# A change to a kernel

A Trainium2 kernel in Tile for eight cores. Each change is traced through the code before it is run; then its result is given, and at the end why.

## The inputs

From the reference program:

~~~python
kernel_name = 'mk_adj_ffn_d1_adj_r2_e0c368'
~~~

The reference program's inputs, by name, type and shape, before any split over the cores:

~~~text
x: bfloat16 [128, 64, 128]
adj: bfloat16 [64, 64]
L0_gnn_W1: bfloat16 [256, 128]
L0_gnn_b1: bfloat16 [256]
L0_gnn_g1: bfloat16 [256]
L0_gnn_be1: bfloat16 [256]
L0_gnn_W2: bfloat16 [128, 256]
L0_gnn_b2: bfloat16 [128]
L0_gnn_g2: bfloat16 [128]
L0_gnn_be2: bfloat16 [128]
L0_ffn_router_w: bfloat16 [8, 128]
L0_ffn_w1: bfloat16 [8, 341, 128]
L0_ffn_w2: bfloat16 [8, 128, 341]
L0_ffn_w3: bfloat16 [8, 341, 128]
~~~

## The kernel

This version passes the check below.

~~~python
import concourse.bass as bass
import concourse.tile as tile
from concourse import mybir
from concourse.libnrt import PhysicalAddress, fabric_of
from concourse.replica_groups import get_dma_mask_from_physical, logical_to_physical_core_id
BF = mybir.dt.bfloat16
F32 = mybir.dt.float32
AF = mybir.ActivationFunctionType
ALU = mybir.AluOpType
AX = mybir.AxisListType
ET = mybir.EngineType
EPS = 1e-5
TOK = 1024
NT = 8
E, H, C = 8, 341, 128
T, Q = 11, 31
NG = 2
KP = 124
NCH = NG * T
LAG = 7
def input_shard_spec():
    return {"x": (("core_a", "core_b", "hbm"), None, None)}
def kernel(tc, ins, outs):
    nc = tc.nc
    with (
        tc.sbuf_pool(name="const", bufs=1) as cp,
        tc.sbuf_pool(name="act", bufs=4) as wp,
        tc.psum_pool(name="ps", bufs=1) as pp,
        tc.manual_schedule(engines={ET.PE, ET.Activation, ET.DVE, ET.Pool, ET.SP}),
    ):
        body(tc, nc, ins, outs[0], cp, wp, pp)
def body(tc, nc, ins, out, cp, wp, pp):
    V, S, G, PE = nc.vector, nc.scalar, nc.gpsimd, nc.tensor
    group = [list(range(8))]
    def sb(shape, dt, name, pool=cp, **kw):
        return pool.tile(shape, dt, name=name, **kw)
    def psum(name, tag, dt):
        return pp.tile([128, 512 if dt is F32 else 1024], dt, name=name, tag=tag, bufs={"g": 6, "w": 1, "d": 1}[tag])
    def psg(name, dt=F32):
        return psum(name, "g", dt)
    def psw(name, dt=F32):
        return psum(name, "w", dt)
    def psd(name, dt=F32):
        return psum(name, "d", dt)
    x_tok = sb([128, NT, C], BF, "x_tok")
    a2 = sb([128, 64], BF, "a2")
    xr = ins["x"].rearrange("b n c -> (b n) c").rearrange("(t p) c -> p t c", p=128)
    w1n = sb([128, 2, 128], BF, "w1n")
    w2n = sb([128, 256], BF, "w2n")
    rwn = sb([8, 128], BF, "rwn")
    bn = sb([128, 6], BF, "bn")
    nat = {nm: sb([KP, NG, T * C], BF, nm + "nat") for nm in ("w1", "w3")}
    nat["w2"] = sb([C, E, H], BF, "w2nat")
    rank = nc.sync.partition_id()
    nc.sync.dma_start(out=x_tok[:, 0:4, :], in_=xr[:, 0:4, :])
    S.dma_start(out=a2[0:64, :], in_=ins["adj"][:, :])
    S.dma_start(out=a2[64:128, :], in_=ins["adj"][:, :])
    nc.sync.dma_start(out=x_tok[:, 4:8, :], in_=xr[:, 4:8, :])
    nc.sync.dma_start(out=w1n[:], in_=ins["L0_gnn_W1"].rearrange("(j p) c -> p j c", p=128))
    nc.sync.dma_start(out=w2n[:], in_=ins["L0_gnn_W2"][:, :])
    nc.sync.dma_start(out=rwn[:], in_=ins["L0_ffn_router_w"][:, :])
    for nm in ("w1", "w3"):
        nc.sync.dma_start(
            out=nat[nm][:],
            in_=ins["L0_ffn_" + nm].rearrange("e h c -> (e h c)").rearrange("(g p f) -> p g f", g=NG, p=KP))
    nc.sync.dma_start(out=nat["w2"][:], in_=ins["L0_ffn_w2"].rearrange("e c h -> c e h"))
    epsc = sb([128, 1], F32, "epsc")
    V.memset(epsc[:], EPS)
    warm = sb([128, 1], F32, "warm")
    S.activation(warm[:], epsc[:], AF.Sqrt)
    ones_f = sb([128, 128], F32, "ones_f")
    id_f = sb([128, 128], F32, "id_f")
    a32 = sb([128, 128], F32, "a32")
    G.memset(ones_f[:], 1.0)
    G.affine_select(out=id_f[:], in_=ones_f[:], compare_op=ALU.is_equal, fill=0.0, base=0,
                    pattern=[[-1, 128]], channel_multiplier=1)
    G.memset(a32[:], 0.0)
    jmat = sb([128, 1], BF, "jmat")
    V.memset(jmat[:], 1.0 / C)
    ident = sb([128, 128], BF, "ident")
    V.tensor_copy(ident[:], id_f[:])
    offd = sb([128, 128], F32, "offd")
    V.tensor_scalar(offd[:], id_f[:], -1.0, 1.0, ALU.mult, ALU.add)
    cmat = sb([128, 128], BF, "cmat")
    V.tensor_scalar(cmat[:], id_f[:], -1.0 / C, None, ALU.add)
    for b in (slice(0, 64), slice(64, 128)):
        G.tensor_tensor(a32[b, b], a2[b, :], id_f[b, b], ALU.add)
    dg = psg("dg")
    PE.matmul(dg[:, 0:1], lhsT=a32[:], rhs=ones_f[:, 0:1], start=True, stop=True)
    st = sb([128, NT, 6], F32, "st")
    mv = sb([128, NT, 2], F32, "mv")
    rstd = sb([128, NT], F32, "rstd")
    nmr = sb([128, NT], F32, "nmr")
    xh = sb([128, NT, C], BF, "xh")
    def ln_stats(t):
        V.bn_stats(st[:, t, :], x_tok[:, t, :])
    def ln_aggr(t):
        V.bn_aggr(mv[:, t, :], st[:, t, :])
    def ln_sqrt(hf):
        sl = slice(4 * hf, 4 * hf + 4)
        S.activation(rstd[:, sl], mv[:, sl, 1], AF.Sqrt, bias=epsc[:, 0:1], scale=1.0)
    def ln_rec(hf):
        sl = slice(4 * hf, 4 * hf + 4)
        V.reciprocal(rstd[:, sl], rstd[:, sl])
        V.scalar_tensor_tensor(nmr[:, sl], mv[:, sl, 0], -1.0, rstd[:, sl], ALU.mult, ALU.mult)
    def ln_apply(t, eng):
        if eng is S:
            S.activation(xh[:, t, :], x_tok[:, t, :], AF.Identity, bias=nmr[:, t:t + 1], scale=rstd[:, t:t + 1])
        else:
            V.tensor_scalar(xh[:, t, :], x_tok[:, t, :], mv[:, t, 0:1], rstd[:, t:t + 1], ALU.subtract, ALU.mult)
    junk = sb([128, 128], F32, "junk")
    rsum = sb([128, 1], F32, "rsum")
    dinv = sb([128, 1], F32, "dinv")
    ahs = sb([128, 128], F32, "ahs")
    ahT = sb([128, 128], BF, "ahT")
    for t in range(4):
        ln_stats(t)
    for t in range(4):
        ln_aggr(t)
    ln_sqrt(0)
    ln_stats(4)
    ln_rec(0)
    ln_apply(2, S)
    ln_stats(5)
    V.scalar_tensor_tensor(junk[:], a32[:], 1.0, offd[:], ALU.mult, ALU.mult, accum_out=rsum[:])
    S.activation(dinv[:], dg[:, 0:1], AF.Sqrt, bias=rsum[:, 0:1], scale=1.0)
    ln_stats(6)
    ln_stats(7)
    V.reciprocal(dinv[:], dinv[:])
    G.tensor_scalar(ahs[:], a32[:], dinv[:, 0:1], None, ALU.mult)
    for t in range(4, 8):
        ln_aggr(t)
    ln_sqrt(1)
    ln_apply(3, S)
    ln_apply(0, V)
    ln_rec(1)
    ln_apply(1, V)
    ln_apply(4, V)
    ln_apply(6, S)
    G.dma_start(out=bn[:, 0:2], in_=ins["L0_gnn_g1"].rearrange("(j p) -> p j", p=128))
    G.dma_start(out=bn[:, 2:4], in_=ins["L0_gnn_be1"].rearrange("(j p) -> p j", p=128))
    G.dma_start(out=bn[:, 4:5], in_=ins["L0_gnn_g2"].rearrange("(j p) -> p j", p=128))
    G.dma_start(out=bn[:, 5:6], in_=ins["L0_gnn_be2"].rearrange("(j p) -> p j", p=128))
    sel = sb([32, 32, Q], BF, "sel")
    G.tensor_copy(sel[:], id_f[0:32, 0:32].unsqueeze(2).to_broadcast([32, 32, Q]))
    ahT_ps = psw("ahT_ps")
    wt_ps = psg("wt_ps", BF)
    xT_ps = psd("xT_ps", BF)
    for t in range(4):
        PE.transpose(xT_ps[:, t * 128:(t + 1) * 128], x_tok[:, t, :], ident[:])
    for j in range(2):
        PE.transpose(wt_ps[:, j * 128:(j + 1) * 128], w1n[:, j, :], ident[:])
    for j in range(2):
        PE.transpose(wt_ps[:, 256 + j * 128:256 + (j + 1) * 128], w2n[:, j * 128:(j + 1) * 128], ident[:])
    PE.transpose(ahT_ps[:, 0:128], ahs[:], id_f[:])
    V.tensor_scalar(ahT[:], ahT_ps[:, 0:128], dinv[:, 0:1], None, ALU.mult)
    ln_apply(5, V)
    ln_apply(7, S)
    for t in range(4, 8):
        PE.transpose(xT_ps[:, t * 128:(t + 1) * 128], x_tok[:, t, :], ident[:])
    PE.transpose(wt_ps[:, 512:520], rwn[:], ident[0:8, 0:8])
    w12T = sb([128, 520], BF, "w12T")
    aggT = sb([128, TOK], BF, "aggT")
    V.tensor_copy(w12T[:], wt_ps[:, 0:520])
    for hf in range(2):
        ag = psg(f"ag{hf}")
        for t in range(4):
            PE.matmul(ag[:, t * 128:(t + 1) * 128], lhsT=xh[:, hf * 4 + t, :], rhs=ahT[:], start=True, stop=True)
        S.copy(aggT[:, hf * 512:(hf + 1) * 512], ag[:])
    xT = sb([128, 2, 512], BF, "xT")
    def reorder(eng, dst, src, **kw):
        d = dst.rearrange("c (a b p) -> c a p b", a=2, b=2)
        s = src.rearrange("c (a p b) -> c a p b", a=2, b=2)
        if kw:
            eng.activation(d, s, AF.Identity, **kw)
        else:
            eng.copy(d, s)
    wT = {"w1": sb([128, NCH, KP], BF, "w1T"), "w3": sb([128, NCH, KP], BF, "w3T"), "w2": sb([KP, NCH, C], BF, "w2T")}
    def wtrans(nm, j0, ps):
        n = min(8, NCH - j0)
        w, rows = (C, KP) if nm == "w2" else (KP, 128)
        for i in range(n):
            g, t = divmod(j0 + i, T)
            if nm == "w2":
                PE.transpose(ps[0:KP, i * w:(i + 1) * w], w2p[:, j0 + i, :, :].rearrange("c e q -> c (e q)"), ident[:])
            else:
                PE.transpose(ps[:, i * w:(i + 1) * w], nat[nm][:, g, t * C:(t + 1) * C], ident[0:KP, 0:KP])
        def evac(eng, a=0, b=n):
            d = wT[nm][:, j0 + a:j0 + b, :].rearrange("p a b -> p (a b)")
            (S.copy if eng is S else V.tensor_copy)(d, ps[0:rows, a * w:b * w])
        return evac
    h_ps = [[None, None], [None, None]]
    st1 = sb([128, 2, 2, 6], F32, "st1")
    for nh in range(2):
        for j in range(2):
            p = psg(f"h{j}{nh}")
            PE.matmul(p[:], lhsT=w12T[:, j * 128:(j + 1) * 128], rhs=aggT[:, nh * 512:(nh + 1) * 512],
                      start=True, stop=True)
            V.bn_stats(st1[:, j, nh, :], p[:])
            h_ps[j][nh] = p
    def exchange(src, n, name):
        rcv = sb([128, 8, n], F32, name)
        with tc.collective(replica_groups=group, shared_outs=[rcv[:]], sems=1, stream=name) as cc:
            inc = cc.remote_dma_broadcast_einops(rcv[:], src, remote_sem=cc.sems[0], repeat="R p f -> S p R f")
            cc.wait_inc(cc.sems[0], inc, acquire=[rcv[:]])
        return rcv
    for hf in range(2):
        reorder(S, xT[:, hf, :], xT_ps[:, hf * 512:(hf + 1) * 512])
    wtrans("w1", 0, psg("tp0", BF))(S)
    wtrans("w1", 8, psw("tp1", BF))(S)
    ev = wtrans("w1", 16, psd("tp2", BF))
    r1 = exchange(st1[:].rearrange("p a b c -> p (a b c)"), 24, "bn1")
    ev(V)
    bnf = sb([128, 6], F32, "bnf")
    V.tensor_copy(bnf[:], bn[:])
    w2p = sb([C, NCH, 4, Q], BF, "w2p")
    for g in range(NG):
        G.tensor_copy(w2p[:, g * T:(g + 1) * T, :, :],
                      nat["w2"][:, 4 * g:4 * g + 4, :].rearrange("c e (q t) -> c t e q", t=T))
    mv1 = sb([128, 2, 2], F32, "mv1")
    s1 = sb([128, 2], F32, "s1")
    nm1 = sb([128, 1], F32, "nm1")
    sh1 = sb([128, 1], F32, "sh1")
    nsh1 = sb([128, 1], F32, "nsh1")
    for j in range(2):
        V.bn_aggr(mv1[:, j, :], r1[:, :, 12 * j:12 * j + 12])
    S.activation(s1[:], mv1[:, :, 1], AF.Sqrt, bias=epsc[:, 0:1], scale=1.0)
    V.tensor_scalar(nm1[:], mv1[:, 0, 0:1], -1.0, None, ALU.mult)
    V.reciprocal(s1[:], s1[:])
    V.tensor_tensor(s1[:], s1[:], bnf[:, 0:2], ALU.mult)
    V.scalar_tensor_tensor(nsh1[:], mv1[:, 1, 0:1], s1[:, 1:2], bnf[:, 3:4], ALU.mult, ALU.subtract)
    S.activation(sh1[:], nm1[:], AF.Identity, bias=bnf[:, 2:3], scale=s1[:, 0:1])
    u = sb([128, 2, TOK], BF, "u")
    for nh in range(2):
        sl = slice(nh * 512, (nh + 1) * 512)
        S.activation(u[:, 0, sl], h_ps[0][nh][:], AF.Relu, bias=sh1[:, 0:1], scale=s1[:, 0:1])
        V.tensor_scalar(u[:, 1, sl], h_ps[1][nh][:], s1[:, 1:2], nsh1[:, 0:1], ALU.mult, ALU.max)
    ob = sb([128, 2, 512], BF, "ob")
    st2 = sb([128, 2, 6], F32, "st2")
    mvl = sb([128, 2], F32, "mvl")
    nml = sb([128, 1], F32, "nml")
    o_ps = []
    for nh in range(2):
        p = psg(f"o{nh}")
        for j in range(2):
            PE.matmul(p[:], lhsT=w12T[:, 256 + j * 128:256 + (j + 1) * 128],
                      rhs=u[:, j, nh * 512:(nh + 1) * 512], start=(j == 0), stop=(j == 1))
        V.bn_stats(st2[:, nh, :], p[:])
        o_ps.append(p)
    xc = []
    for hf in range(2):
        p = psg(f"xc{hf}")
        PE.matmul(p[:], lhsT=cmat[:], rhs=xT[:, hf, :], start=True, stop=False)
        xc.append(p)
    r2 = exchange(st2[:].rearrange("p a b -> p (a b)"), 12, "bn2")
    V.bn_aggr(mvl[:], st2[:].rearrange("p a b -> p (a b)"))
    V.tensor_scalar(nml[:], mvl[:, 0:1], -1.0, None, ALU.mult)
    for nh in range(2):
        reorder(S, ob[:, nh, :], o_ps[nh][:], bias=nml[:, 0:1], scale=1.0)
    wtrans("w3", 0, psw("tp3", BF))(V)
    ev_w3_8 = wtrans("w3", 8, psd("tp4", BF))
    mv2 = sb([128, 2], F32, "mv2")
    s2 = sb([128, 1], F32, "s2")
    dm = sb([128, 1], F32, "dm")
    t2 = sb([128, 1], F32, "t2")
    t2b = sb([128, 1], BF, "t2b")
    cms = sb([128, 128], BF, "cms")
    ct2 = sb([128, 1], F32, "ct2")
    V.bn_aggr(mv2[:], r2[:].rearrange("p a b -> p (a b)"))
    S.activation(s2[:], mv2[:, 1:2], AF.Sqrt, bias=epsc[:, 0:1], scale=1.0)
    V.tensor_tensor(dm[:], mvl[:, 0:1], mv2[:, 0:1], ALU.subtract)
    V.reciprocal(s2[:], s2[:])
    V.tensor_tensor(s2[:], s2[:], bnf[:, 4:5], ALU.mult)
    V.tensor_scalar(cms[:], cmat[:], s2[:, 0:1], None, ALU.mult)
    V.scalar_tensor_tensor(t2b[:], dm[:], s2[:, 0:1], bnf[:, 5:6], ALU.mult, ALU.add)
    ct_ps = psg("ct_ps")
    PE.matmul(xc[0][:], lhsT=cms[:], rhs=ob[:, 0, :], start=False, stop=True)
    PE.matmul(ct_ps[:, 0:1], lhsT=cmat[:], rhs=t2b[:], start=True, stop=True)
    PE.matmul(xc[1][:], lhsT=cms[:], rhs=ob[:, 1, :], start=False, stop=True)
    V.tensor_copy(ct2[:], ct_ps[:, 0:1])
    ev_w3_8(V)
    wtrans("w3", 16, psw("tp5", BF))(V)
    sq = [sb([128, 512], BF, f"sq{hf}") for hf in range(2)]
    rs = sb([128, 8], F32, "rs")
    rb = sb([128, 8], BF, "rb")
    xhT = sb([128, 2, 512], BF, "xhT")
    rB = [None, None]
    vr = [None, None]
    def ln2_var(hf):
        S.activation(sq[hf][:], xc[hf][:], AF.Square, bias=ct2[:, 0:1], scale=1.0)
        vr[hf] = psg("vr0") if hf == 0 else psw("vr1")
        for t in range(4):
            PE.matmul(vr[hf][:, t:t + 1], lhsT=sq[hf][:, t * 128:(t + 1) * 128], rhs=jmat[:], start=True, stop=True)
    def ln2_sqrt(hf):
        sl = slice(4 * hf, 4 * hf + 4)
        S.activation(rs[:, sl], vr[hf][:, 0:4], AF.Sqrt, bias=epsc[:, 0:1], scale=1.0)
    def ln2_apply(hf):
        sl = slice(4 * hf, 4 * hf + 4)
        with nc.allow_low_precision("scale of a bf16 activation"):
            V.reciprocal(rb[:, sl], rs[:, sl])
        rB[hf] = psg("rB0") if hf == 0 else psd("rB1")
        for t in range(4):
            PE.matmul(rB[hf][:, t * 128:(t + 1) * 128], lhsT=rb[:, 4 * hf + t:4 * hf + t + 1].to_broadcast([128, 128]),
                      rhs=ident[:], start=True, stop=True)
    def ln2_out(hf):
        V.tensor_copy(rBs[:, hf, :], rB[hf][:])
        V.scalar_tensor_tensor(xhT[:, hf, :], xc[hf][:], ct2[:, 0:1], rBs[:, hf, :], ALU.add, ALU.mult)
    rBs = sb([128, 2, 512], BF, "rBs")
    ln2_var(0)
    ln2_sqrt(0)
    ln2_apply(0)
    ln2_var(1)
    ln2_sqrt(1)
    zb = sb([128, 1], F32, "zb")
    S.activation(zb[:], rs[:, 7:8], AF.Silu, scale=0.0)
    ln2_out(0)
    ln2_apply(1)
    ln2_out(1)
    lgs, m8, d, th, den, ex, mk, em = ([sb([128, 4, 8], F32, f"{n}{h}") for h in range(2)]
                                       for n in ("lgs", "m8", "d", "th", "den", "ex", "mk", "em"))
    gt = [sb([128, 4, 8], BF, f"gt{h}") for h in range(2)]
    z, s12 = ([sb([128, 4, 1], F32, f"{n}{h}") for h in range(2)] for n in ("z", "s12"))
    gtT = [sb([32, 128], BF, f"gtT{h}") for h in range(2)]
    gB = sb([KP, 2, NG, 512], BF, "gB")
    bc = lambda a: a.to_broadcast([128, 4, 8])
    def gates_logits(h):
        lg = psw(f"lg{h}")
        for t in range(4):
            PE.matmul(lg[:, t * 8:(t + 1) * 8], lhsT=xhT[:, h, t * 128:(t + 1) * 128],
                      rhs=w12T[:, 512:520], start=True, stop=True)
        return lg
    def gates_a(h, lg):
        V.tensor_copy(lgs[h][:], lg[:, 0:32].rearrange("p (t e) -> p t e", e=8))
        for t in range(4):
            V.max(m8[h][:, t, :], lgs[h][:, t, :])
        V.tensor_tensor(d[h][:], lgs[h][:], bc(m8[h][:, :, 0:1]), ALU.subtract)
        S.activation(th[h][:], d[h][:], AF.Tanh, bias=zb[:, 0:1], scale=0.5)
        V.tensor_tensor(mk[h][:], lgs[h][:], bc(m8[h][:, :, 1:2]), ALU.is_ge)
    def gates_b(h):
        V.tensor_scalar(den[h][:], th[h][:], -1.0, 1.0, ALU.mult, ALU.add)
        V.reciprocal(den[h][:], den[h][:])
        V.scalar_tensor_tensor(ex[h][:], th[h][:], 1.0, den[h][:], ALU.add, ALU.mult)
        V.tensor_tensor(em[h][:], ex[h][:], mk[h][:], ALU.mult)
        V.tensor_reduce(z[h][:, :, 0], ex[h][:], AX.X, ALU.add)
        V.tensor_reduce(s12[h][:, :, 0], em[h][:], AX.X, ALU.add)
        V.scalar_tensor_tensor(s12[h][:], z[h][:], 1e-9, s12[h][:], ALU.mult, ALU.add)
        V.reciprocal(s12[h][:], s12[h][:])
        V.tensor_tensor(gt[h][:], em[h][:], bc(s12[h][:]), ALU.mult)
    def gates_t(h):
        tp = psw(f"gtT_ps{h}", BF)
        PE.transpose(tp[0:32, 0:128], gt[h][:].rearrange("p t e -> p (t e)"), ident[:])
        V.tensor_copy(gtT[h][:], tp[0:32, 0:128])
    def gates_c(h, g, eng):
        gp = psg(f"gp{h}{g}")
        for t in range(4):
            k = t * 8 + 4 * g
            PE.matmul(gp[0:KP, t * 128:(t + 1) * 128], lhsT=sel[:, k:k + 4, :].rearrange("p a b -> p (a b)"),
                      rhs=gtT[h][:], start=True, stop=True)
        (S.copy if eng is S else V.tensor_copy)(gB[:, h, g, :], gp[0:KP, :])
    x1T = sb([128, 2, 512], BF, "x1T")
    def resid(hf):
        G.tensor_scalar(x1T[:, hf, :], ob[:, hf, :], s2[:, 0:1], t2[:, 0:1], ALU.mult, ALU.add)
        G.tensor_tensor(x1T[:, hf, :], x1T[:, hf, :], xT[:, hf, :], ALU.add)
    y = {}
    vv, hg = {}, {}
    seq = [(hf, j) for hf in range(2) for j in range(NCH)]
    NB = LAG + 5
    def up(hf, j, copy, mul):
        p1 = psg(f"p1_{hf}_{j}")
        PE.matmul(p1[0:KP, :], lhsT=wT["w1"][:, j, :], rhs=xhT[:, hf, :], start=True, stop=True)
        p3 = psg(f"p3_{hf}_{j}")
        PE.matmul(p3[0:KP, :], lhsT=wT["w3"][:, j, :], rhs=xhT[:, hf, :], start=True, stop=True)
        s = sb([KP, 512], BF, "s", wp, bufs=6)
        S.activation(s[:], p1[0:KP, :], AF.Silu)
        h3 = p3
        if copy:
            h3 = sb([KP, 512], BF, "h3", wp, bufs=6)
            S.copy(h3[:], p3[0:KP, :])
        v = sb([KP, 512], BF, "v", wp, bufs=NB)
        def fin():
            mul.tensor_tensor(v[:], h3[0:KP, :], s[:], ALU.mult)
            vv[hf, j] = v
        return fin
    def gate(i):
        hf, j = seq[i]
        w = sb([KP, 512], BF, "hgt", wp, bufs=NB)
        eng = V if i % 5 in (1, 3) or i >= 2 * NCH - 3 else G
        eng.tensor_tensor(w[:], vv.pop((hf, j))[:], gB[:, hf, j // T, :], ALU.mult)
        hg[hf, j] = w
    ybank = lambda hf, t: (y[hf][t // 2 if hf else 0], (t % 2 if hf else t) * 128)
    def down(hf, j, t):
        b, o = ybank(hf, t)
        PE.matmul(b[:, o:o + 128], lhsT=hg[hf, j][:, t * 128:(t + 1) * 128], rhs=wT["w2"][:, j, :],
                  start=(j == 0 and o == 0), stop=False, skip_group_check=True)
    def down_x(hf, t):
        b, o = ybank(hf, t)
        PE.matmul(b[:, o:o + 128], lhsT=x1T[:, hf, t * 128:(t + 1) * 128], rhs=ident[:],
                  start=False, stop=True, skip_group_check=True)
    yo = [sb([128, 512], BF, f"yo{hf}") for hf in range(2)]
    gath = sb([128, 8, 2, 512], BF, "gath")
    rank0 = lambda arm: arm.logical - arm.logical % 8
    orow = out.rearrange("b n c -> (b n) c").rearrange("(r h a p b) c -> h a p r (b c)", r=8, h=2, a=2, b=2)
    def finish(hf, a0, a1):
        cs = slice(a0 * 256, a1 * 256)
        S.copy(yo[hf][:, cs], y[hf][a0][:, 0:(a1 - a0) * 256])
        g = gath[:, :, hf, cs]
        with tc.collective(replica_groups=group, shared_outs=[g], sems=1, stream=f"out{hf}{a0}") as cc:
            for arm in tc.SwitchCoreId([ET.Pool], n=128):
                r = arm.logical % 8
                dst = PhysicalAddress.from_phys(logical_to_physical_core_id(rank0(arm)))
                if r == 0:
                    cc.wait_entry_barrier(synchronizes=[g])
                    cc.wait_inc(cc.sems[0], sum(
                        get_dma_mask_from_physical(logical_to_physical_core_id(arm.logical + k), arm.pa.phys).bit_count()
                        for k in range(1, 8)), acquire=[g])
                else:
                    cc.remote_dma(g[:, r, :], yo[hf][:, cs], remote_sem=cc.sems[0], pid=dst.pnc, routing_id=dst.rid,
                                  dma_engine_mask=get_dma_mask_from_physical(arm.pa.phys, dst.phys))
        with tc.If(rank == 0):
            for a in range(a0, a1):
                ca = slice(a * 256, (a + 1) * 256)
                nc.sync.dma_start(out=orow[hf, a][:, 0:1, :], in_=yo[hf][:, ca].unsqueeze(1))
                nc.sync.dma_start(out=orow[hf, a][:, 1:8, :], in_=gath[:, 1:8, hf, ca])
    done = 0
    fin_prev = None
    for i, (hf, j) in enumerate(seq):
        copy = i in (0, 2, 4, 6) or (i > 8 and i % 4 == 2)
        fin = up(hf, j, copy, G if i in (2, 6) else V)
        if i == 0:
            gates_a(0, gates_logits(0))
        if i == 1:
            gates_b(0)
            wtrans("w2", 0, psw("tpw20", BF))(S)
        if i == 2:
            V.scalar_tensor_tensor(t2[:], dm[:], s2[:, 0:1], bnf[:, 5:6], ALU.mult, ALU.add)
        if fin_prev:
            fin_prev()
        fin_prev = fin
        if i == 4:
            gates_t(0)
            gates_c(0, 0, S)
        if i == 5:
            gates_c(0, 1, S)
            gates_a(1, gates_logits(1))
        if i == 6:
            gates_b(1)
            wtrans("w2", 8, psw("tpw21", BF))(S)
        if i == 8:
            resid(0)
            wtrans("w2", 16, psw("tpw22", BF))(S)
        if i == 12:
            gates_t(1)
            gates_c(1, 0, S)
            gates_c(1, 1, S)
        if i == 20:
            resid(1)
        while i >= 5 and done < min(i - 1, 2 * i - 9):
            gate(done)
            done += 1
        if i >= LAG:
            k = seq[i - LAG]
            if k == (0, 0):
                y[0] = [psd("y0")]
            if k == (1, 0):
                y[1] = [psw("y1a"), psd("y1b")]
            for t in range(4):
                down(*k, t)
            if k == (0, NCH - 1):
                for t in range(4):
                    down_x(0, t)
                finish(0, 0, 2)
    fin_prev()
    while done < 2 * NCH:
        gate(done)
        done += 1
    for j in range(NCH - LAG, NCH - 3):
        for t in range(4):
            down(1, j, t)
    for t in range(4):
        for j in range(NCH - 3, NCH):
            down(1, j, t)
        down_x(1, t)
        if t % 2:
            finish(1, t // 2, t // 2 + 1)
~~~

## The check

Each version is built for the chip and then run in the instruction-level simulator with its race detector on. The run must end, and the outputs must be finite and agree with the reference within bounds. A version can fail by a data race, a semaphore race, a deadlock, NaN or inf, wrong values, a read of memory that it has not written, or a refusal by the build. The simulator fills memory that was never written with NaN and refuses most reads of bytes that still belong to an earlier tile. Tile gives a tile its slot at its first write; tiles of one tag take their slots in the order in which the code first writes them, while other ready work may be reordered; a deadlock over slots is found when the kernel is built. The race detector takes semaphore waits and drains, with what follows from them, as order. Queue order serves between TensorE's matmuls and transposes, except in the row-tile case below; on another engine it does not order a compute instruction's write after an earlier compute instruction's read, whatever the distance. It also counts as data races, when nothing orders them, two engines on one PSUM bank and 32-partition quadrant, reads included; two matmuls from different row tiles of one tiling mode into one bank and quadrant; and two Pool instructions in which different Q7 cores both read or both write the same 16 partitions, the cores being counted from each operand's start partition. A wait on an engine's compute instruction covers its earlier compute instructions. Most reads of SBUF or PSUM bytes last written under another tensor's name are refused, padding included.

## Change 1, to the kernel above

~~~diff
--- before.py
+++ after.py
@@ -17,7 +17,7 @@
 NG = 2
 KP = 124
 NCH = NG * T
-LAG = 7
+LAG = 5
 def input_shard_spec():
     return {"x": (("core_a", "core_b", "hbm"), None, None)}
 def kernel(tc, ins, outs):
@@ -51,7 +51,6 @@
     bn = sb([128, 6], BF, "bn")
     nat = {nm: sb([KP, NG, T * C], BF, nm + "nat") for nm in ("w1", "w3")}
     nat["w2"] = sb([C, E, H], BF, "w2nat")
-    rank = nc.sync.partition_id()
     nc.sync.dma_start(out=x_tok[:, 0:4, :], in_=xr[:, 0:4, :])
     S.dma_start(out=a2[0:64, :], in_=ins["adj"][:, :])
     S.dma_start(out=a2[64:128, :], in_=ins["adj"][:, :])
@@ -64,6 +63,7 @@
             out=nat[nm][:],
             in_=ins["L0_ffn_" + nm].rearrange("e h c -> (e h c)").rearrange("(g p f) -> p g f", g=NG, p=KP))
     nc.sync.dma_start(out=nat["w2"][:], in_=ins["L0_ffn_w2"].rearrange("e c h -> c e h"))
+    rank = nc.sync.partition_id()
     epsc = sb([128, 1], F32, "epsc")
     V.memset(epsc[:], EPS)
     warm = sb([128, 1], F32, "warm")
@@ -71,6 +71,8 @@
     ones_f = sb([128, 128], F32, "ones_f")
     id_f = sb([128, 128], F32, "id_f")
     a32 = sb([128, 128], F32, "a32")
+    mhalf = sb([128, 4], F32, "mhalf")
+    V.memset(mhalf[:], -0.5)
     G.memset(ones_f[:], 1.0)
     G.affine_select(out=id_f[:], in_=ones_f[:], compare_op=ALU.is_equal, fill=0.0, base=0,
                     pattern=[[-1, 128]], channel_multiplier=1)
@@ -107,7 +109,7 @@
         if eng is S:
             S.activation(xh[:, t, :], x_tok[:, t, :], AF.Identity, bias=nmr[:, t:t + 1], scale=rstd[:, t:t + 1])
         else:
-            V.tensor_scalar(xh[:, t, :], x_tok[:, t, :], mv[:, t, 0:1], rstd[:, t:t + 1], ALU.subtract, ALU.mult)
+            eng.tensor_scalar(xh[:, t, :], x_tok[:, t, :], mv[:, t, 0:1], rstd[:, t:t + 1], ALU.subtract, ALU.mult)
     junk = sb([128, 128], F32, "junk")
     rsum = sb([128, 1], F32, "rsum")
     dinv = sb([128, 1], F32, "dinv")
@@ -118,23 +120,23 @@
     for t in range(4):
         ln_aggr(t)
     ln_sqrt(0)
+    V.scalar_tensor_tensor(junk[:], a32[:], 1.0, offd[:], ALU.mult, ALU.mult, accum_out=rsum[:])
+    S.activation(dinv[:], dg[:, 0:1], AF.Sqrt, bias=rsum[:, 0:1], scale=1.0)
     ln_stats(4)
     ln_rec(0)
+    ln_apply(1, G)
     ln_apply(2, S)
     ln_stats(5)
-    V.scalar_tensor_tensor(junk[:], a32[:], 1.0, offd[:], ALU.mult, ALU.mult, accum_out=rsum[:])
-    S.activation(dinv[:], dg[:, 0:1], AF.Sqrt, bias=rsum[:, 0:1], scale=1.0)
+    V.reciprocal(dinv[:], dinv[:])
     ln_stats(6)
+    V.tensor_scalar(ahs[:], a32[:], dinv[:, 0:1], None, ALU.mult)
     ln_stats(7)
-    V.reciprocal(dinv[:], dinv[:])
-    G.tensor_scalar(ahs[:], a32[:], dinv[:, 0:1], None, ALU.mult)
     for t in range(4, 8):
         ln_aggr(t)
     ln_sqrt(1)
     ln_apply(3, S)
     ln_apply(0, V)
     ln_rec(1)
-    ln_apply(1, V)
     ln_apply(4, V)
     ln_apply(6, S)
     G.dma_start(out=bn[:, 0:2], in_=ins["L0_gnn_g1"].rearrange("(j p) -> p j", p=128))
@@ -206,13 +208,21 @@
         return rcv
     for hf in range(2):
         reorder(S, xT[:, hf, :], xT_ps[:, hf * 512:(hf + 1) * 512])
+    rwc_ps = psw("rwc_ps")
+    PE.matmul(rwc_ps[:, 0:8], lhsT=cmat[:], rhs=w12T[:, 512:520], start=True, stop=True)
+    rwf = sb([128, 8], F32, "rwf")
+    rwb = sb([128, 2, 8], BF, "rwb")
+    r1 = exchange(st1[:].rearrange("p a b c -> p (a b c)"), 24, "bn1")
+    V.tensor_copy(rwf[:], rwc_ps[:, 0:8])
     wtrans("w1", 0, psg("tp0", BF))(S)
+    ev = wtrans("w1", 16, psd("tp2", BF))
     wtrans("w1", 8, psw("tp1", BF))(S)
-    ev = wtrans("w1", 16, psd("tp2", BF))
-    r1 = exchange(st1[:].rearrange("p a b c -> p (a b c)"), 24, "bn1")
     ev(V)
+    ev3 = [wtrans("w3", 0, psd("tp3", BF)), wtrans("w3", 8, psw("tp4", BF)), wtrans("w3", 16, psg("tp5", BF))]
+    V.tensor_copy(rwb[:, 0, :], rwf[:])
     bnf = sb([128, 6], F32, "bnf")
     V.tensor_copy(bnf[:], bn[:])
+    V.tensor_tensor(rwb[:, 1, :], rwf[:], rwb[:, 0, :], ALU.subtract)
     w2p = sb([C, NCH, 4, Q], BF, "w2p")
     for g in range(NG):
         G.tensor_copy(w2p[:, g * T:(g + 1) * T, :, :],
@@ -247,18 +257,26 @@
                       rhs=u[:, j, nh * 512:(nh + 1) * 512], start=(j == 0), stop=(j == 1))
         V.bn_stats(st2[:, nh, :], p[:])
         o_ps.append(p)
+    r2 = exchange(st2[:].rearrange("p a b -> p (a b)"), 12, "bn2")
+    ev3[0](S)
+    ev3[1](S)
     xc = []
     for hf in range(2):
         p = psg(f"xc{hf}")
         PE.matmul(p[:], lhsT=cmat[:], rhs=xT[:, hf, :], start=True, stop=False)
         xc.append(p)
-    r2 = exchange(st2[:].rearrange("p a b -> p (a b)"), 12, "bn2")
+    lg = psd("lg")
+    def logits(src, w, start):
+        for i in range(8):
+            for k in range(2):
+                PE.matmul(lg[:, i * 8:(i + 1) * 8], lhsT=src[:, i // 4, (i % 4) * 128:(i % 4 + 1) * 128],
+                          rhs=w[:, k, :], start=start and i == 0 and k == 0, stop=False, skip_group_check=True)
+    logits(xT, rwb, True)
     V.bn_aggr(mvl[:], st2[:].rearrange("p a b -> p (a b)"))
     V.tensor_scalar(nml[:], mvl[:, 0:1], -1.0, None, ALU.mult)
     for nh in range(2):
         reorder(S, ob[:, nh, :], o_ps[nh][:], bias=nml[:, 0:1], scale=1.0)
-    wtrans("w3", 0, psw("tp3", BF))(V)
-    ev_w3_8 = wtrans("w3", 8, psd("tp4", BF))
+    ev3[2](V)
     mv2 = sb([128, 2], F32, "mv2")
     s2 = sb([128, 1], F32, "s2")
     dm = sb([128, 1], F32, "dm")
@@ -266,6 +284,8 @@
     t2b = sb([128, 1], BF, "t2b")
     cms = sb([128, 128], BF, "cms")
     ct2 = sb([128, 1], F32, "ct2")
+    rsf = sb([128, 8], F32, "rsf")
+    rsb = sb([128, 2, 8], BF, "rsb")
     V.bn_aggr(mv2[:], r2[:].rearrange("p a b -> p (a b)"))
     S.activation(s2[:], mv2[:, 1:2], AF.Sqrt, bias=epsc[:, 0:1], scale=1.0)
     V.tensor_tensor(dm[:], mvl[:, 0:1], mv2[:, 0:1], ALU.subtract)
@@ -273,77 +293,62 @@
     V.tensor_tensor(s2[:], s2[:], bnf[:, 4:5], ALU.mult)
     V.tensor_scalar(cms[:], cmat[:], s2[:, 0:1], None, ALU.mult)
     V.scalar_tensor_tensor(t2b[:], dm[:], s2[:, 0:1], bnf[:, 5:6], ALU.mult, ALU.add)
+    G.tensor_scalar(rsf[:], rwf[:], s2[:, 0:1], None, ALU.mult)
+    G.tensor_copy(rsb[:, 0, :], rsf[:])
+    G.tensor_tensor(rsb[:, 1, :], rsf[:], rsb[:, 0, :], ALU.subtract)
+    V.scalar_tensor_tensor(t2[:], dm[:], s2[:, 0:1], bnf[:, 5:6], ALU.mult, ALU.add)
     ct_ps = psg("ct_ps")
+    ev2 = wtrans("w2", 0, psg("tpw20", BF))
+    ev2(S, 0, 4)
     PE.matmul(xc[0][:], lhsT=cms[:], rhs=ob[:, 0, :], start=False, stop=True)
     PE.matmul(ct_ps[:, 0:1], lhsT=cmat[:], rhs=t2b[:], start=True, stop=True)
     PE.matmul(xc[1][:], lhsT=cms[:], rhs=ob[:, 1, :], start=False, stop=True)
     V.tensor_copy(ct2[:], ct_ps[:, 0:1])
-    ev_w3_8(V)
-    wtrans("w3", 16, psw("tp5", BF))(V)
+    logits(ob, rsb, False)
+    PE.matmul(lg[:, 0:64].rearrange("p (t e) -> p t e", e=8), lhsT=t2b[:, 0:1].to_broadcast([128, 128]),
+              rhs=rwb[:, 0:1, :].to_broadcast([128, 8, 8]), start=False, stop=True, skip_group_check=True)
     sq = [sb([128, 512], BF, f"sq{hf}") for hf in range(2)]
-    rs = sb([128, 8], F32, "rs")
+    xcs = [sb([128, 512], F32, f"xcs{hf}") for hf in range(2)]
+    rs = sb([128, 4], F32, "rs")
+    rr = sb([128, 8], F32, "rr")
     rb = sb([128, 8], BF, "rb")
     xhT = sb([128, 2, 512], BF, "xhT")
+    vr = [None, None]
     rB = [None, None]
-    vr = [None, None]
     def ln2_var(hf):
-        S.activation(sq[hf][:], xc[hf][:], AF.Square, bias=ct2[:, 0:1], scale=1.0)
         vr[hf] = psg("vr0") if hf == 0 else psw("vr1")
         for t in range(4):
             PE.matmul(vr[hf][:, t:t + 1], lhsT=sq[hf][:, t * 128:(t + 1) * 128], rhs=jmat[:], start=True, stop=True)
-    def ln2_sqrt(hf):
-        sl = slice(4 * hf, 4 * hf + 4)
-        S.activation(rs[:, sl], vr[hf][:, 0:4], AF.Sqrt, bias=epsc[:, 0:1], scale=1.0)
-    def ln2_apply(hf):
-        sl = slice(4 * hf, 4 * hf + 4)
-        with nc.allow_low_precision("scale of a bf16 activation"):
-            V.reciprocal(rb[:, sl], rs[:, sl])
-        rB[hf] = psg("rB0") if hf == 0 else psd("rB1")
+    def ln2_bcast(hf):
+        rB[hf] = psg("rB0") if hf == 0 else psw("rB1")
         for t in range(4):
             PE.matmul(rB[hf][:, t * 128:(t + 1) * 128], lhsT=rb[:, 4 * hf + t:4 * hf + t + 1].to_broadcast([128, 128]),
                       rhs=ident[:], start=True, stop=True)
     def ln2_out(hf):
-        V.tensor_copy(rBs[:, hf, :], rB[hf][:])
-        V.scalar_tensor_tensor(xhT[:, hf, :], xc[hf][:], ct2[:, 0:1], rBs[:, hf, :], ALU.add, ALU.mult)
-    rBs = sb([128, 2, 512], BF, "rBs")
-    ln2_var(0)
-    ln2_sqrt(0)
-    ln2_apply(0)
-    ln2_var(1)
-    ln2_sqrt(1)
-    zb = sb([128, 1], F32, "zb")
-    S.activation(zb[:], rs[:, 7:8], AF.Silu, scale=0.0)
-    ln2_out(0)
-    ln2_apply(1)
-    ln2_out(1)
-    lgs, m8, d, th, den, ex, mk, em = ([sb([128, 4, 8], F32, f"{n}{h}") for h in range(2)]
-                                       for n in ("lgs", "m8", "d", "th", "den", "ex", "mk", "em"))
+        V.tensor_tensor(xhT[:, hf, :], rB[hf][:], xcs[hf][:], ALU.mult)
+    dd, m8, d, th, den, ex, mk, em, em2 = ([sb([128, 4, 8], F32, f"{n}{h}") for h in range(2)]
+                                       for n in ("dd", "m8", "d", "th", "den", "ex", "mk", "em", "em2"))
     gt = [sb([128, 4, 8], BF, f"gt{h}") for h in range(2)]
-    z, s12 = ([sb([128, 4, 1], F32, f"{n}{h}") for h in range(2)] for n in ("z", "s12"))
+    s12 = [sb([128, 4, 1], F32, f"s12{h}") for h in range(2)]
     gtT = [sb([32, 128], BF, f"gtT{h}") for h in range(2)]
     gB = sb([KP, 2, NG, 512], BF, "gB")
     bc = lambda a: a.to_broadcast([128, 4, 8])
-    def gates_logits(h):
-        lg = psw(f"lg{h}")
+    def gates_max(h):
+        l = lg[:, 32 * h:32 * h + 32].rearrange("p (t e) -> p t e", e=8)
         for t in range(4):
-            PE.matmul(lg[:, t * 8:(t + 1) * 8], lhsT=xhT[:, h, t * 128:(t + 1) * 128],
-                      rhs=w12T[:, 512:520], start=True, stop=True)
-        return lg
-    def gates_a(h, lg):
-        V.tensor_copy(lgs[h][:], lg[:, 0:32].rearrange("p (t e) -> p t e", e=8))
-        for t in range(4):
-            V.max(m8[h][:, t, :], lgs[h][:, t, :])
-        V.tensor_tensor(d[h][:], lgs[h][:], bc(m8[h][:, :, 0:1]), ALU.subtract)
+            V.max(m8[h][:, t, :], l[:, t, :])
+        V.tensor_tensor(dd[h][:], l, bc(m8[h][:, :, 0:1]), ALU.subtract)
+        V.tensor_tensor(mk[h][:], l, bc(m8[h][:, :, 1:2]), ALU.is_ge)
+    def gates_a(h):
+        V.tensor_tensor(d[h][:], dd[h][:], bc(rr[:, 4 * h:4 * h + 4].unsqueeze(2)), ALU.mult)
         S.activation(th[h][:], d[h][:], AF.Tanh, bias=zb[:, 0:1], scale=0.5)
-        V.tensor_tensor(mk[h][:], lgs[h][:], bc(m8[h][:, :, 1:2]), ALU.is_ge)
     def gates_b(h):
         V.tensor_scalar(den[h][:], th[h][:], -1.0, 1.0, ALU.mult, ALU.add)
         V.reciprocal(den[h][:], den[h][:])
         V.scalar_tensor_tensor(ex[h][:], th[h][:], 1.0, den[h][:], ALU.add, ALU.mult)
+        V.scalar_tensor_tensor(em2[h][:], mk[h][:], 1e-9, ex[h][:], ALU.add, ALU.mult)
         V.tensor_tensor(em[h][:], ex[h][:], mk[h][:], ALU.mult)
-        V.tensor_reduce(z[h][:, :, 0], ex[h][:], AX.X, ALU.add)
-        V.tensor_reduce(s12[h][:, :, 0], em[h][:], AX.X, ALU.add)
-        V.scalar_tensor_tensor(s12[h][:], z[h][:], 1e-9, s12[h][:], ALU.mult, ALU.add)
+        V.tensor_reduce(s12[h][:, :, 0], em2[h][:], AX.X, ALU.add)
         V.reciprocal(s12[h][:], s12[h][:])
         V.tensor_tensor(gt[h][:], em[h][:], bc(s12[h][:]), ALU.mult)
     def gates_t(h):
@@ -357,6 +362,8 @@
             PE.matmul(gp[0:KP, t * 128:(t + 1) * 128], lhsT=sel[:, k:k + 4, :].rearrange("p a b -> p (a b)"),
                       rhs=gtT[h][:], start=True, stop=True)
         (S.copy if eng is S else V.tensor_copy)(gB[:, h, g, :], gp[0:KP, :])
+    zb = sb([128, 1], F32, "zb")
+    vs = sb([128, 4], F32, "vs")
     x1T = sb([128, 2, 512], BF, "x1T")
     def resid(hf):
         G.tensor_scalar(x1T[:, hf, :], ob[:, hf, :], s2[:, 0:1], t2[:, 0:1], ALU.mult, ALU.add)
@@ -421,40 +428,58 @@
                 ca = slice(a * 256, (a + 1) * 256)
                 nc.sync.dma_start(out=orow[hf, a][:, 0:1, :], in_=yo[hf][:, ca].unsqueeze(1))
                 nc.sync.dma_start(out=orow[hf, a][:, 1:8, :], in_=gath[:, 1:8, hf, ca])
+    S.activation(sq[0][:], xc[0][:], AF.Square, bias=ct2[:, 0:1], scale=1.0)
+    for hf in range(2):
+        V.tensor_scalar(xcs[hf][:], xc[hf][:], ct2[:, 0:1], None, ALU.add)
+    ln2_var(0)
+    S.activation(rs[:], vr[0][:, 0:4], AF.Sqrt, bias=epsc[:, 0:1], scale=1.0)
+    S.activation(zb[:], rs[:, 3:4], AF.Silu, scale=0.0)
+    with nc.allow_low_precision("scale of a bf16 activation"):
+        V.reciprocal(rb[:, 0:4], rs[:])
+    ln2_bcast(0)
+    V.reciprocal(rr[:, 0:4], rs[:])
+    gates_max(0)
+    gates_a(0)
+    ln2_out(0)
+    resid(0)
+    S.activation(sq[1][:], xcs[1][:], AF.Square)
     done = 0
     fin_prev = None
     for i, (hf, j) in enumerate(seq):
-        copy = i in (0, 2, 4, 6) or (i > 8 and i % 4 == 2)
-        fin = up(hf, j, copy, G if i in (2, 6) else V)
+        copy = i in (0, 2, 4) or (i > 8 and i % 4 == 2)
+        fin = up(hf, j, copy, V)
         if i == 0:
-            gates_a(0, gates_logits(0))
-        if i == 1:
+            ln2_var(1)
             gates_b(0)
-            wtrans("w2", 0, psw("tpw20", BF))(S)
-        if i == 2:
-            V.scalar_tensor_tensor(t2[:], dm[:], s2[:, 0:1], bnf[:, 5:6], ALU.mult, ALU.add)
+            V.tensor_scalar(vs[:], vr[1][:, 0:4], EPS, None, ALU.add)
+            gates_t(0)
+            G.tensor_tensor(rr[:, 4:8], vs[:], mhalf[:], ALU.pow)
+            G.tensor_copy(rb[:, 4:8], rr[:, 4:8])
+            resid(1)
         if fin_prev:
             fin_prev()
         fin_prev = fin
+        if i == 1:
+            gates_c(0, 0, S)
+            gates_c(0, 1, S)
+        if i == 2:
+            gates_max(1)
+        if i == 3:
+            gates_a(1)
+            ev2(S, 4, 8)
+            ln2_bcast(1)
         if i == 4:
-            gates_t(0)
-            gates_c(0, 0, S)
-        if i == 5:
-            gates_c(0, 1, S)
-            gates_a(1, gates_logits(1))
+            ln2_out(1)
         if i == 6:
-            gates_b(1)
             wtrans("w2", 8, psw("tpw21", BF))(S)
         if i == 8:
-            resid(0)
+            gates_b(1)
             wtrans("w2", 16, psw("tpw22", BF))(S)
-        if i == 12:
+        if i == 10:
             gates_t(1)
             gates_c(1, 0, S)
             gates_c(1, 1, S)
-        if i == 20:
-            resid(1)
-        while i >= 5 and done < min(i - 1, 2 * i - 9):
+        while i >= 2 and done < min(i - 1, 2 * i - 3):
             gate(done)
             done += 1
         if i >= LAG:
~~~

### Trace

1. Hunks in order.
- `LAG` 7 to 5; so `NB` 12 to 10 (`v`, `hgt`).
- `rank` read moves after the SP loads; `mhalf` [128,4] is new.
- `ln_apply` accepts Pool and tile 1 goes there; `ahs` goes from Pool to Vector, its chain earlier.
- `rwc_ps` (tag w), `rwf`, `rwb` are new; the `bn1` exchange moves up; `tp2` is written before `tp1`; the w3 transposes move up as `tp3` (d), `tp4` (w), `tp5` (g).
- `bn2` moves up; `lg` (d) becomes an accumulation over xT, ob and t2b.
- `rsf`, `rsb`, an early `t2`, and `tpw20` (g), evacuated in two halves.
- LN2 uses `xcs`, `rr`, `pow`; gates are rewritten and their loop placement changes.

2. Setup. `ln_apply(1, G)` follows `ln_rec(0)`, which writes `rstd[:, 0:4]`; `mv[:,1]` was aggregated earlier. Operands are SBUF only, so Pool may read them. `V.tensor_scalar(ahs...)` follows `V.reciprocal(dinv...)`, which follows the Sqrt on `dg` and `rsum`; `offd` and `a32` are written above. `rank` is still read before the first `tc.If(rank == 0)`. These close.

3. Tag w, one slot, first-write order: `ahT_ps`, `rwc_ps`, `tp1`, `tp4`, `vr1`, `gtT_ps0`, `rB1`, `tpw21`, `tpw22`, `gtT_ps1`, `y1a`. Is each last reader ahead of any work that needs the next tile?
- `ahT_ps`: Vector `ahT`, before `ag`.
- `rwc_ps`: `V.tensor_copy(rwf...)`, placed before the Vector evacuation `ev(V)`, and needing only cmat and w12T.
- `tp1`: `(S)` at once. `tp4`: `ev3[1](S)` before the `xc` code; `vr1` comes at i=0.
- `vr1`: `V.tensor_scalar(vs...)`, ahead of `gates_t(0)`. `gtT_ps0`: Vector copy inside `gates_t`.
- `rB1` at i=3, read by `ln2_out(1)` at i=4; `tpw21` at i=6, `tpw22` at i=8, `gtT_ps1` at i=10, `y1a` at i=22+5=27. No cycle.

4. Tag d, one slot: `xT_ps`, `tp2`, `tp3`, `lg`, `y0`, `y1b`. `xT_ps` is read by both `reorder` calls; `tp2` by `ev(V)`, which depends on nothing later on TensorE; `tp3` by `ev3[0](S)`, after the `u` activations. Those need r1, not `lg`. `lg` is last read by `gates_max(1)` at i=2, and `y0` starts at i=5. `y0` is drained by `finish(0, 0, 2)` at i=26; `y1b` starts at i=27. Closed.

5. Tag g, six slots. With h00, h10, h01, h11, `tp0` and `tp5` all six are held; `tp5` needs `ag0`/`ag1`, released by the `aggT` copies. o0, o1, xc0, xc1 take the slots of `tp0` and the h tiles after `u`. `tpw20` is written before `ct_ps`; live then are xc0, xc1, perhaps o0, o1, `tp5`, and each of the last three has a reader already issued that waits on no later TensorE work.

6. Question: `tpw20` stays live until `ev2(S, 4, 8)` at i=3; can TensorE starve? After it come `ct_ps`, `vr0`, `rB0`, p1_0, p3_0, p1_1, p3_1, gp00, gp01. Were slots taken in strict rotation, a tile six places on would demand `tpw20`'s slot and ScalarE would wait on gp00 first, a cycle. But slots come from a pool of free ones, so the other five serve: `ct_ps` is freed by `ct2`, xc0 and xc1 by `sq[0]` and `xcs`, `vr0` by `rs`, `rB0` by `ln2_out(0)`, p1_0 by Silu, p3_0 by the i=0 copy. p3_1 waits for fin1 at i=2, leaving four slots for gp00, gp01, p1_2, p3_2. Closed, resting on the free-pool allocation.

7. `lg` accumulation. Only i=0, k=0 has `start` true. The Trainium skill's PSUM page says that clears the bits of the whole bank on the written quadrants; the other column groups find clear bits and overwrite, then k=1, `ob` and `t2b` add. All outputs span 128 partitions, so no quadrant is left unset. No second start enters this bank. The final matmul has shapes lhsT [128,128], rhs [128,8,8], output 64 columns: consistent. Values: `rwf` is (I−1/C)·rw; the sum is the centred (x + s2·ob + t2)·rw, unscaled. The scale 1/std is positive, so `max` and `is_ge` are unaffected, and `dd * rr` restores the difference. hi/lo parts in `rwb` and `rsb` keep precision; `rsb` is written by Pool after `s2`, from `rwf`.

8. Gate sum: `em2 = (mk + 1e-9) * ex`, so its sum is s12 + 1e-9·z, as before. `V.tensor_tensor(dd, l, bc(m8))` has one PSUM input and one SBUF input, as does `mk`; legal under the PSUM page's limit of one PSUM tensor input. `xhT` takes `rB` in PSUM and `xcs` in SBUF: legal.

9. LN2 half 1: `sq[1]` squares `xcs[1]`, which already holds ct2. `vs` adds EPS, Pool computes `pow` −0.5 on SBUF tiles with a positive base, then copies into `rb[:, 4:8]`. `mhalf` is written by a memset. Whether Pool accepts `pow` the Trainium skill does not say; it remains a risk of refusal, with no line against it. `rr[:, 4:8]` is read at i=3, `rb` at i=3, `xhT[:,1]` at i=22: all written earlier. `zb` is silu(0·rs)=0, written before `gates_a(0)`.

10. xc banks: ScalarE reads xc0 for `sq[0]` while Vector reads it for `xcs[0]`. Same bank, two engines; Tile serializes any same-bank pair of two engines within a tensor. `tpw20` has one reader engine. Closed.

11. Loop. At i=2 `min(1, 1)` gives gate 0; fin0 ran at i=1, and gB[0] was filled at i=1. At i=3 gate 1, fin1 ran at i=2. At i=43 done reaches 42; gates 42, 43 follow. Down at i uses i−5, gated at i−3. Last in loop: 43−5=38, j=16; the tail starts at `NCH - LAG` = 17 and goes to 18, then 19 to 21. No gap. `hgt` with ten slots holds at most about five live tiles at the end. gB half 1 is ready at i=10, first used by gate 22 at i=24. w2 chunks 4–7 are evacuated at i=3, used from i=9; 8–15 at i=6, used from i=13; 16–21 at i=8, used from i=21.

12. `resid(0)` runs before the loop; `t2` is now written right after `t2b`, so both `resid` calls read written bytes. `x1T` is consumed at i=26 and in the tail. Exchange moves: st1 and st2 are complete at each new place, and no `bn` consumer precedes its wait.

13. SBUF: `xcs` adds 4 KiB, `rBs` gives back 2 KiB and `NB` gives back 4 KiB, so the total falls slightly.

14. Weighing: no certain fault was found. The riskiest new access is TensorE's slot for p3_1 while `tpw20` is half evacuated; it closes with five other slots turning over. Next are Pool `pow` and small numerical shifts. The forecast is a pass.

Verdict before the run: it passes the check (chance of passing: 80 in 100).

### Result

The version passed the check.

## Why change 1 passed

A near version deadlocked:

~~~text
concourse.bass_interp.DeadlockException: Deadlock detected!
Tile gtT_ps0_529 (needed by I-530, InstMatmult from kernel.py::356) is waiting for a slot of tag 'w' of pool 'ps' (bufs=1); all of that tag's slots are held by vr1_516.
If the tiles on a line above must be live at the same time, raise bufs= for their tag or give some of them another tag.
Core 0, ins I-531, InstTensorCopy from kernel.py::357 deadlocked waiting for instruction I-530, InstMatmult from kernel.py::356 to complete in instruction I-531
Core 0, ins I-532, InstTensorScalarPtr from kernel.py::455 deadlocked waiting for instruction I-531, InstTensorCopy from kernel.py::357 to start in instruction I-532
[cut]
~~~

From that version to this one:

~~~diff
--- before.py
+++ after.py
@@ -452,6 +452,6 @@
             ln2_var(1)
             gates_b(0)
+            V.tensor_scalar(vs[:], vr[1][:, 0:4], EPS, None, ALU.add)
             gates_t(0)
-            V.tensor_scalar(vs[:], vr[1][:, 0:4], EPS, None, ALU.add)
             G.tensor_tensor(rr[:, 4:8], vs[:], mhalf[:], ALU.pow)
             G.tensor_copy(rb[:, 4:8], rr[:, 4:8])
~~~

The tightest place is tag `w`, which has one slot. At i=0 `ln2_var(1)` puts `vr1` there, and `gates_t(0)` asks the same slot for `gtT_ps0`. The only reader of `vr1` is `V.tensor_scalar(vs[:], vr[1][:, 0:4], EPS, None, ALU.add)`. It needs only the `vr1` matmuls and stands on the Vector queue before the `gtT` copy inside `gates_t(0)`, so `vr1` is released before the transpose needs its slot.

The near version differs only in having that line after `gates_t(0)`. Its message names the cycle: `gtT_ps0_529`, needed by I-530, waits for the slot held by `vr1_516`; the copy I-531 waits for I-530; I-532, the `InstTensorScalarPtr`, waits for I-531 to start. By its place in the code I-532 is the `vs` read, the release that everything waits for.

The rule comes from the code and the message: with `bufs=1`, the last reader of the old tile must not be queued behind work that needs the new one.

In the kernel before the change, `vr1` was read on ScalarE by `ln2_sqrt(1)`, ahead of the next `w` tile, `lg0`.

On tag `g`, `tpw20` stays half evacuated until i=3, but the other five slots turn over meanwhile.

The trace in hindsight. The forecast was right. Step 3 decided it: it places `vr1`'s reader "ahead of `gates_t(0)`", the order whose reversal deadlocked.

Step 6 errs in its hypothetical: "ScalarE would wait on gp00 first". Counted from `tpw20`, the sixth later tile is p1_1, so with six slots in rotation ScalarE would stop at the Silu on p1_1, queued before the gp00 copy. The actual argument, using free slots, stands.

Step 14 names the p3_1 slot as the riskiest access; the near version's run points to `vr1` on tag `w`.

Step 9's open doubt, Pool `pow`, is settled for the build and the simulator; a chip run is not run.

To carry over. When a change reorders work around a PSUM tag with `bufs=1`, check that each tile's last reader is queued ahead of any instruction on its own engine that waits for the next tile of that tag.
